# A change to a kernel

A Trainium2 kernel in Tile for eight cores. Each change is traced through the code before it is run; then its result is given, and at the end why.

## The inputs

From the reference program:

~~~python
kernel_name = 'mk_xattn_ffn_d1_seqx_r2_a7e938'
~~~

The reference program's inputs, by name, type and shape, before any split over the cores:

~~~text
x: bfloat16 [8, 1024, 512]
ctx_1024: bfloat16 [8, 64, 512]
L0_xattn_Wq: bfloat16 [512, 512]
L0_xattn_bq: bfloat16 [512]
L0_xattn_Wk: bfloat16 [512, 512]
L0_xattn_bk: bfloat16 [512]
L0_xattn_Wv: bfloat16 [512, 512]
L0_xattn_bv: bfloat16 [512]
L0_xattn_Wo: bfloat16 [512, 512]
L0_xattn_bo: bfloat16 [512]
L0_ffn_w_freq_real: bfloat16 [512, 512]
L0_ffn_w_freq_imag: bfloat16 [512, 512]
L0_ffn_bias: bfloat16 [512]
~~~

## The kernel

This version passes the check below.

~~~python
import re
import ml_dtypes
import numpy as np
from concourse import bass, mybir
from concourse.libnrt import ArmIdentity, get_fabric
BF = mybir.dt.bfloat16
F32 = mybir.dt.float32
ET = mybir.EngineType
AF = mybir.ActivationFunctionType
OP = mybir.AluOpType
D = 512
ISQ = 1.0 / float(np.sqrt(32.0))
WS = ("Wq", "Wk", "Wv", "Wo")
PE_COL = 1.0 / 1950
R_LO, R_HI = 1e-30, 1e20
XN_ENG = {"DVE": 0.33}
def input_shard_spec():
    return {"L0_xattn_" + k: (("core_a", "core_b"), "hbm") for k in WS}
def rank0_of(arm):
    base = arm.logical - arm.logical % 8
    for k in range(128):
        a = ArmIdentity(k, n=128)
        if a.logical == base:
            return a.pa
def dft_tables():
    n = np.arange(D)
    ang = 2.0 * np.pi * (np.outer(n, n) % D) / D
    c, s = np.cos(ang), np.sin(ang)
    c1, s1 = c.copy(), s.copy()
    c1[0], s1[0] = 0.0, 0.0
    f1 = np.zeros((8, 128, 4, 192))
    for r in range(8):
        rows = np.array([t * 128 + 16 * r + i for t in range(4) for i in range(16)])
        blk = np.concatenate([c1[:, rows], s1[:, rows], -c1[:, rows]], axis=1)
        f1[r] = blk.reshape(4, 128, 192).transpose(1, 0, 2)
    f2 = np.concatenate([c[:, 0:257], s[:, 1:256]], axis=1).reshape(4, 128, D).transpose(1, 0, 2) / D
    return f1.astype(ml_dtypes.bfloat16), f2.astype(ml_dtypes.bfloat16)
class Op:
    def __init__(self, name, engs, fn, deps=(), prio=0.0, ready=0.0, alloc=None, uses=()):
        self.name, self.engs, self.fn, self.prio, self.ready = name, engs, fn, prio, ready
        self.deps, self.alloc, self.uses = list(deps), alloc, list(uses)
PR = {"T": 5.56, "st": 2.11, "xT": -16.61, "q": 7.42, "s": 4.48, "av": 16.65, "aT": -45.39, "wo": -8.62,
      "x1": 14.55, "f": 7.25, "fT": 1.7, "guard": 63.79, "v": -16.25, "A": 2.54, "M": -8.6, "c1": 0.4,
      "c2": -9.75, "c3": 16.18, "c4": 16.29, "c5": 13.47, "f3": 3.11, "f4": 8.54, "f5": 22.02, "f6": -17.76,
      "a6": -1.06, "a7": 31.47, "bias": 0.43, "win": 0.03}
CHUNKS = [(0, 2), (2, 2), (4, 1), (5, 1), (6, 1), (7, 1)]
FIRST = {"warm": -20, "ctx": -8.4, "bq": -8.4, "k": -7}
def priority(name, p):
    m = re.match(r"(warm|ctx|bqe?|ke?|ve?|Ae?|Mall|Me?|guard|[wt]W[qkvo]|bW|tW|loads|st|rs|xn|xT|xb|qe|q|s|ex|"
                 r"av|nm|aT|wo|re|sb|rb|xc|x1T|fi|f)(\d*)e?\d?$", name)
    g, d = m.group(1), m.group(2)
    if g == "guard":
        return p["guard"]
    if g[1:] in WS or g == "tW" or g in ("bW", "loads"):
        return -10.0
    if g in ("warm", "ctx", "bq", "bqe", "k", "ke", "v", "ve", "A", "Ae", "M", "Me", "Mall"):
        k = {"bqe": "bq", "ke": "k", "ve": "v", "Ae": "A", "Me": "M", "Mall": "M"}.get(g, g)
        return FIRST.get(k, p.get(k)) + (0.1 * int(d) if g == "A" else 0.0)
    if g in ("st", "xn", "xT", "xb"):
        c = next(i for i, (j0, n) in enumerate(CHUNKS) if j0 <= int(d[0]) < j0 + n)
    elif g in ("rs", "q", "qe", "s", "ex"):
        c = int(d[0])
    if g in ("st", "xn", "xT", "rs", "q", "qe", "s", "ex", "xb"):
        base = CHUNKS[c][0] * p["T"] + p.get(f"c{c}", 0.0)
        if g in ("st", "rs", "xn"):
            return base + p["st"] + (-7 if c == 0 else 0) + (0.5 if g == "xn" else 0)
        if g == "xT":
            return base + p["xT"] + (-7 if c == 0 else 0)
        if g == "xb":
            return base + 8
        if g in ("q", "qe"):
            return base + p["q"] + int(d[1]) + (-7.6 if c == 0 else 0)
        return base + p["s"] + 0.5 * int(d[1])
    j = int(d[0])
    base = j * p["T"] + p.get(f"a{j}", 0.0)
    if g in ("f", "fi"):
        return j * p["fT"] + p["f"] + p.get(f"f{j}", 0.0)
    return base + p[{"nm": "av", "re": "wo", "sb": "x1", "rb": "x1", "xc": "x1", "x1T": "x1"}.get(g, g)] + \
        (0.5 if g == "xc" else 0.0)
def list_schedule(ops, bufs, p=PR, lat=0.2):
    window, users = p["win"], {}
    for o in ops:
        o.prio = priority(o.name, p)
        for k in o.uses:
            users.setdefault(k, []).append(o.name)
    free, done, on, owner, order = {}, {}, {}, {p: [] for p in bufs}, []
    left = list(ops)
    while left:
        cands = []
        for o in left:
            if not all(d in done for d in o.deps):
                continue
            t_res = 0.0
            if o.alloc:
                pool, key = o.alloc
                if len(owner[pool]) >= bufs[pool]:
                    old = users[owner[pool][-bufs[pool]]]
                    if any(u not in done for u in old):
                        continue
                    t_res = max(done[u] for u in old) + lat
            for e, cost in o.engs.items():
                t = max([free.get(e, 0.0), o.ready, t_res] + [done[d] + (lat if on[d] != e else 0.0) for d in o.deps])
                bias = p["bias"] if len(o.engs) > 1 and e == "DVE" else 0.0
                cands.append((t, t + cost, o.prio, t + cost + bias, o, e))
        assert cands, [o.name for o in left]
        best = {}
        for c in cands:
            o = c[4]
            if o.name not in best or c[3] < best[o.name][3]:
                best[o.name] = c
        cands = list(best.values())
        t0 = min(c[0] for c in cands)
        e0 = min((c for c in cands if c[0] == t0), key=lambda c: c[2])[5]
        t, end, _, _, o, e = min((c for c in cands if c[5] == e0 and c[0] <= t0 + window), key=lambda c: (c[2], c[0]))
        free[e], done[o.name], on[o.name] = end, end, e
        if o.alloc:
            owner[o.alloc[0]].append(o.alloc[1])
        order.append((o, e, t))
        left.remove(o)
    return order
def kernel(tc, ins, outs):
    nc = tc.nc
    out = outs[0]
    x = ins["x"]
    ctx = ins["ctx_1024"]
    fab = get_fabric()
    f1_np, f2_np = dft_tables()
    ident_d = nc.inline_tensor(np.eye(128).astype(ml_dtypes.bfloat16), name="ident_c")
    f1_d = nc.inline_tensor(f1_np.reshape(8, 128, 768), name="f1_c")
    f2_d = nc.inline_tensor(f2_np.reshape(128, 2048), name="f2_c")
    pid = nc.partition_id([ET.SP])
    with (
        tc.sbuf_pool(name="const", bufs=1) as cp,
        tc.sbuf_pool(name="work", bufs=4) as wp,
        tc.sbuf_pool(name="slow", bufs=1) as zp,
        tc.psum_pool(name="psm", bufs=5) as psm,
        tc.psum_pool(name="psw", bufs=1) as psw,
        tc.psum_pool(name="psa", bufs=1) as psa,
    ):
        ident = cp.tile([128, 128], BF, name="ident")
        wn = {k: cp.tile([128, 256], BF, name=f"n{k}") for k in WS}
        ws = {k: cp.tile([128, 2, 128], BF, name=f"s{k}") for k in WS}
        ctxn = cp.tile([64, D], BF, name="ctxn")
        xp = [cp.tile([128, 1, D], BF, name=f"x{j}") for j in range(2)]
        xp += [cp.tile([128, 2, D], BF, name=f"xp{c}") for c in range(1, 4)]
        xt = [xp[0][:, 0, :], xp[1][:, 0, :]] + [xp[2 + c][:, u, :] for c in range(3) for u in range(2)]
        wr = cp.tile([128, 4, D], BF, name="wr")
        wi = cp.tile([128, 4, D], BF, name="wi")
        f1 = cp.tile([128, 4, 192], BF, name="f1")
        f2 = cp.tile([128, 4, D], BF, name="f2")
        brow = {k: cp.tile([1, D], BF, name="b" + k) for k in ("bq", "bv")}
        bbc = {k: cp.tile([128, D], BF, name="b" + k) for k in ("bo", "fb")}
        def wload(eng, k):
            eng.dma_start(out=wn[k][:], in_=ins["L0_xattn_" + k][:, :])
        def xload(eng, i):
            n = 1 if i < 2 else 2
            j = i if i < 2 else 2 * (i - 1)
            eng.dma_start(out=xp[i][:], in_=x[bass.ds(pid, 1), j * 128:(j + n) * 128, :].rearrange("a (c p) i -> p (a c) i", p=128))
        def row(nm):
            return ins[nm][:].rearrange("(a n) -> a n", a=1)
        nc.scalar.dma_start(out=ident[:], in_=ident_d[:, :])
        wload(nc.scalar, "Wq")
        wload(nc.scalar, "Wk")
        wload(nc.gpsimd, "Wv")
        wload(nc.gpsimd, "Wo")
        for k in ("bq", "bv"):
            nc.gpsimd.dma_start(out=brow[k][:], in_=row("L0_xattn_" + k))
        xload(nc.sync, 0)
        xload(nc.sync, 1)
        nc.sync.dma_start(out=ctxn[:], in_=ctx[bass.ds(pid, 1), :, :].rearrange("a k d -> k (a d)"))
        xload(nc.sync, 2)
        def late_loads(e):
            def load(out, in_):
                d = nc.sync.dma_start(out=out, in_=in_)
                for k in WS:
                    tc.add_manual_dep(d.ins, evac[k].ins.name,
                                      mybir.DependencyInfo(mybir.DependencyClass.Sync, mybir.DependencyReason.DATA),
                                      reason="the weights go first")
            def fl(t, name):
                load(t[:], ins[name][:, :].rearrange("(c p) i -> p c i", p=128))
            def xl(i):
                j = 2 * (i - 1)
                load(xp[i][:], x[bass.ds(pid, 1), j * 128:(j + 2) * 128, :].rearrange("a (c p) i -> p (a c) i", p=128))
            load(f1[:].rearrange("p a b -> p (a b)"), f1_d[bass.ds(pid, 1), :, :].rearrange("a p f -> p (a f)"))
            fl(wr, "L0_ffn_w_freq_real")
            fl(wi, "L0_ffn_w_freq_imag")
            load(bbc["bo"][:], row("L0_xattn_bo").to_broadcast([128, D]))
            load(f2[:].rearrange("p a b -> p (a b)"), f2_d[:, :])
            xl(3)
            load(bbc["fb"][:], row("L0_ffn_bias").to_broadcast([128, D]))
            xl(4)
        nc.scalar.preload_act_table_set("natural_log_exp_and_others")
        eps = cp.tile([128, 1], F32, name="eps")
        nc.gpsimd.memset(eps[:], 1e-5)
        ones = cp.tile([1, 128], BF, name="ones")
        nc.gpsimd.memset(ones[:], 1.0)
        junk = cp.tile([128, D], BF, name="junk")
        warm = cp.tile([128, D], BF, name="warm")
        nc.vector.memset(warm[:], 0.0)
        kbd = cp.tile([128, 4, 2, 128], BF, name="kbd")
        nc.vector.memset(kbd[:], 0.0)
        vbd = cp.tile([128, 8, 66], BF, name="vbd")
        nc.vector.memset(vbd[:], 0.0)
        nc.vector.memset(vbd[0:64, :, 32:33], 1.0)
        nc.vector.memset(vbd[64:128, :, 65:66], 1.0)
        Mall = cp.tile([128, 4, D], BF, name="Mall")
        mine = cp.tile([64, D], BF, name="mine")
        stage = [cp.tile([128, D], BF, name=f"st{j}") for j in range(8)]
        land = cp.tile([128, 7, 8, D], BF, name="land")
        xb = [cp.tile([128, D], BF, name=f"xb{j}") for j in range(8)]
        wT = {k: cp.tile([128, 4, 2, 2, 128], BF, name="t" + k) for k in WS}
        ctxT = cp.tile([128, 4, 2, 64], BF, name="ctxT")
        bqc = cp.tile([128, 4], F32, name="bqc")
        AT = cp.tile([128, 4, 128], BF, name="AT")
        ps, sb, evac = {}, {}, {}
        ops = []
        def new(pool, key, shape, dt):
            if pool == "psa":
                ps[key] = psa.tile(shape, dt, name="psa_t")
                return ps[key]
            n = int(np.prod(shape[1:]))
            ap = psm.tile([128, D], F32, name="psm_t")[:]
            if dt == BF:
                ap = ap.bitcast(BF)
            ap = ap[0:shape[0], 0:n]
            if len(shape) == 3:
                ap = ap.rearrange("p (a b) -> p a b", a=shape[1])
            ps[key] = ap
            return ap
        def add(name, engs, cost, fn, deps=(), prio=0.0, ready=0.0, alloc=None, uses=()):
            if isinstance(engs, str):
                engs = {engs: cost}
            if alloc:
                alloc = (alloc, name)
                uses = [name] + list(uses)
            ops.append(Op(name, engs, fn, deps, prio, ready, alloc, uses))
        def move(e, o, i):
            return nc.vector.tensor_copy(o, i) if e == "DVE" else nc.scalar.copy(o, i)
        EVB = {"DVE": 0.34, "ACT": 0.48}
        def transpose_op(name, rows, dst, deps, prio, ready=0.0, cols=128):
            def pe(e):
                t = new("psm", name, [128, 4, cols], BF)
                for i, r in enumerate(rows()):
                    nc.tensor.transpose(t[:, i, :], r, ident[0:cols, 0:cols])
            add(name, "PE", cols * 4 * PE_COL, pe, deps, prio, ready, alloc="psm")
            add(name + "e", EVB, 0, lambda e: move(e, dst(), ps[name][:]), [name], prio, uses=[name])
        def warm_pe(e, n=6):
            t = psw.tile([128, D], F32, name="psw_t")
            for _ in range(n):
                nc.tensor.matmul(t[:], lhsT=warm[:, 0:128], rhs=warm[:], start=True, stop=True)
        add("warm0", "PE", 2.7, warm_pe, [], -20, 0.4)
        add("warm1", "PE", 1.0, lambda e: warm_pe(e, 4), ["wWo"], -20)
        add("warm2", "PE", 0.45, lambda e: warm_pe(e, 2), ["xT0"], -20)
        for w, k in enumerate(WS):
            def w_pe(e, k=k):
                t = new("psm", "w" + k, [128, 2, 128], BF)
                for i in range(2):
                    nc.tensor.transpose(t[:, i, :], wn[k][:, i * 128:(i + 1) * 128], ident[:])
            add("w" + k, "PE", 0.22, w_pe, [], ready=(3.1, 3.3, 3.8, 4.4)[w], alloc="psm")
            add("w" + k + "e", {"DVE": .22, "ACT": .33}, 0,
                lambda e, k=k: evac.__setitem__(k, move(e, ws[k][:], ps["w" + k])), ["w" + k], uses=["w" + k])
        def w_bcast(e):
            with tc.collective(replica_groups=[list(range(8))], shared_outs=[wT[k][:] for k in WS], sems=4) as cc:
                incs = [cc.remote_dma_broadcast_einops(wT[k][:].rearrange("p a b t o -> p (a b) (t o)"),
                                                       ws[k][:].rearrange("p t o -> p (t o)"), remote_sem=cc.sems[n],
                                                       repeat="R p f -> S p R f") for n, k in enumerate(WS)]
                for n, k in enumerate(WS):
                    cc.wait_inc(cc.sems[n], incs[n], acquire=[wT[k][:]])
        add("bW", "POOL", 0.2, w_bcast, ["w" + k + "e" for k in WS])
        for n, k in enumerate(WS):
            add("t" + k, "DMA", 1.45 if n else 1.2, lambda e: None, ["t" + WS[n - 1] if n else "bW"])
        add("loads", "SP", 0.0, late_loads, ["w" + k + "e" for k in WS])
        add("tW", "POOL", 0.1, lambda e: None, ["tWo"])
        def ctx_pe(e):
            t = new("psm", "ctx", [128, 4, 64], BF)
            for i in range(4):
                nc.tensor.transpose(t[:, i, :], ctxn[:, i * 128:(i + 1) * 128], ident[0:64, 0:64])
        add("ctx", "PE", 0.22, ctx_pe, [], -8.4, 4.8, alloc="psm")
        add("ctxe0", {"ACT": .28}, 0, lambda e: move(e, ctxT[:, :, 0, :], ps["ctx"][:]), ["ctx"], -9, uses=["ctx"])
        add("ctxe1", {"ACT": .28}, 0, lambda e: move(e, ctxT[:, :, 1, :], ps["ctx"][:]), ["ctx"], -9, uses=["ctx"])
        def bq_pe(e):
            t = new("psm", "bq", [128, 4], F32)
            for i in range(4):
                nc.tensor.matmul(t[:, i:i + 1], lhsT=brow["bq"][:, i * 128:(i + 1) * 128], rhs=ones[:, 0:1],
                                 start=True, stop=True)
        add("bq", "PE", 0.18, bq_pe, [], -8.4, 4.8, alloc="psm")
        add("bqe", "DVE", 0.1, lambda e: nc.vector.tensor_copy(bqc[:], ps["bq"][:]), ["bq"], -9, uses=["bq"])
        def k_pe(e):
            t = new("psm", "k", [128, 4, 64], F32)
            for o in range(4):
                for i in range(4):
                    nc.tensor.matmul(t[:, o, :], lhsT=wT["Wk"][:, o, i // 2, i % 2, :], rhs=ctxT[:, i, 0, :],
                                     start=(i == 0), stop=(i == 3))
        def k_evac(hs):
            def fn(e):
                for h in hs:
                    dst = kbd[32 * h:32 * h + 32, :, h // 2, (h % 2) * 64:(h % 2) * 64 + 64]
                    src = ps["k"][32 * h:32 * h + 32, :, :]
                    if e == "ACT":
                        nc.scalar.mul(dst, src, ISQ)
                    else:
                        nc.vector.tensor_scalar(dst, src, ISQ, None, OP.mult)
            return fn
        add("k", "PE", 0.6, k_pe, ["ctxe0"] + ["tWk"], -7, alloc="psm")
        add("ke0", "DVE", 0.7, k_evac((0, 2)), ["k"], -7, uses=["k"])
        add("ke1", "ACT", 0.75, k_evac((1, 3)), ["k"], -7, uses=["k"])
        def v_pe(e):
            t = new("psm", "v", [128, D], F32)
            for i in range(4):
                nc.tensor.matmul(t[:], lhsT=ctxT[:, i, :, :].rearrange("p a k -> p (a k)"), rhs=wT["Wv"][:, :, i // 2, i % 2, :],
                                 start=(i == 0), stop=False)
            nc.tensor.matmul(t[:], lhsT=ones[:], rhs=brow["bv"][:], start=False, stop=True)
        def v_src(h):
            return ps["v"][64 * h:64 * h + 64].rearrange("p (u a d) -> p u a d", u=8, a=2)[:, :, h, :]
        add("v", "PE", 2560 * PE_COL, v_pe, ["ctxe0", "ctxe1"] + ["tWv"], 5, alloc="psm")
        add("ve0", EVB, 0, lambda e: move(e, vbd[0:64, :, 0:32], v_src(0)), ["v"], 5, uses=["v"])
        add("ve1", EVB, 0, lambda e: move(e, vbd[64:128, :, 33:65], v_src(1)), ["v"], 5, uses=["v"])
        def spec1(k):
            def fn(e):
                if k == 0:
                    new("psm", "A0", [128, 4, 128], F32)
                for d in range(4):
                    nc.tensor.matmul(ps["A0"][:, k, :], lhsT=wr[:, d, k * 128:(k + 1) * 128], rhs=f1[:, d, 0:128],
                                     start=(d == 0), stop=False)
                for d in range(4):
                    nc.tensor.matmul(ps["A0"][:, k, :], lhsT=wi[:, d, k * 128:(k + 1) * 128], rhs=f1[:, d, 64:192],
                                     start=False, stop=(d == 3))
            return fn
        for k in range(4):
            add(f"A{k}", "PE", 1024 * PE_COL, spec1(k), [f"A{k - 1}"] if k else [], 6 + .1 * k, 15.1,
                alloc=None if k else "psm", uses=[] if not k else ["A0"])
        add("Ae", {"DVE": .6, "ACT": .48}, 0, lambda e: move(e, AT[:], ps["A0"][:]), ["A3"], 6, uses=["A0"])
        def spec2(e):
            t = new("psm", "M", [64, D], F32)
            for a, (lo, hi) in enumerate(((0, 257), (257, 512))):
                for k in range(4):
                    nc.tensor.matmul(t[:, lo:hi], lhsT=AT[:, k, a * 64:(a + 1) * 64], rhs=f2[:, k, lo:hi],
                                     start=(k == 0), stop=(k == 3))
        qs = cp.tile([64, 256], F32, name="qs")
        def spec_e(e):
            p = ps["M"]
            nc.vector.tensor_copy(qs[:, 0:255], p[:, 257:512])
            nc.vector.tensor_copy(mine[:, 0:257:256], p[:, 0:257:256])
            nc.vector.tensor_tensor(mine[:, 1:256], p[:, 1:256], qs[:, 0:255], OP.add)
            nc.vector.tensor_tensor(mine[:, 511:256:-1], p[:, 1:256], qs[:, 0:255], OP.subtract)
        def bcast(e):
            with tc.collective(replica_groups=[list(range(8))], shared_outs=[Mall[:]], sems=1) as cc:
                inc = cc.remote_dma_broadcast_einops(Mall[:], mine[:], remote_sem=cc.sems[0],
                                                     repeat="R (t i) c -> S (R i) t c",
                                                     sizes={"t": 4, "i": 16})
                cc.wait_inc(cc.sems[0], inc, acquire=[Mall[:]])
        add("M", "PE", 2048 * PE_COL, spec2, ["Ae"], 6, 16.9, alloc="psm")
        add("Me", "DVE", 1.12, spec_e, ["M"], 6, uses=["M"])
        add("Mall", "POOL", 3.2, bcast, ["Me"], 6)
        XREADY = (3.5, 4.3, 5.5, 5.5, 17.6, 17.6, 19.0, 19.0)
        T = 4.7
        CH = list(CHUNKS)
        chunk_of = {j0 + u: (c, u) for c, (j0, n) in enumerate(CH) for u in range(n)}
        def st1(e, c, u, j):
            st = wp.tile([128, 6], F32, name="st")
            nc.vector.bn_stats(st[:], xt[j])
            nc.vector.bn_aggr(sb["mv", c][:, u, :], st[:])
        def rs1(e, c, lo, hi):
            rs = sb["rs", c][:, lo:hi, :]
            nc.scalar.activation(rs, sb["mv", c][:, lo:hi, 1:2], AF.Ln, bias=eps[:])
            nc.scalar.activation(rs, rs, AF.Exp, scale=-0.5)
        def xn(e, c, u, j):
            sb["xn", j] = wp.tile([128, D], BF, name="xn")
            eng = nc.vector if e == "DVE" else nc.gpsimd
            eng.tensor_scalar(sb["xn", j][:], xt[j], sb["mv", c][:, u, 0:1], sb["rs", c][:, u, :],
                              OP.subtract, OP.mult)
        def xb_f(e, j):
            nc.gpsimd.tensor_tensor(xb[j][:], xt[j], bbc["bo"][:], OP.add)
        def q_pe(e, c, n, h):
            t = new("psm", f"q{c}{h}", [128, 2, n], F32)
            for a in range(2):
                o = 2 * h + a
                for i in range(4):
                    nc.tensor.matmul(t[:, a, :], lhsT=wT["Wq"][:, o, i // 2, i % 2, :],
                                     rhs=sb["xT", c][:, i, :], start=(i == 0), stop=(i == 3))
        def q_ev(e, c, n, h):
            t, d = ps[f"q{c}{h}"], sb["qT", c][:, 2 * h:2 * h + 2, :]
            if e == "DVE":
                nc.vector.tensor_tensor(d, t, bqc[:, 2 * h:2 * h + 2].unsqueeze(2).to_broadcast([128, 2, n]), OP.add)
            else:
                for a in range(2):
                    nc.scalar.activation(d[:, a, :], t[:, a, :], AF.Identity, bias=bqc[:, 2 * h + a:2 * h + a + 1])
        def s_pe(e, c, n, o, w):
            t = new("psm", f"s{c}{o}", [128, 2 * w, n], F32)
            for a in range(2 * w):
                nc.tensor.matmul(t[:, a, :], lhsT=kbd[:, o + a // 2, a % 2, :], rhs=sb["qT", c][:, o + a // 2, :],
                                 start=True, stop=True)
        def s_ex(e, c, o, w):
            nc.scalar.activation(sb["ex", c][:, 2 * o:2 * o + 2 * w, :], ps[f"s{c}{o}"], AF.Exp)
        for c, (j0, nt) in enumerate(CH):
            b, n = j0 * T, nt * 128
            bl, bq_ = (-7, -7.6) if c == 0 else (b, b)
            sb["mv", c] = cp.tile([128, nt, 2], F32, name=f"mv{c}")
            sb["rs", c] = cp.tile([128, nt, 1], F32, name=f"rs{c}")
            sb["xT", c] = cp.tile([128, 4, n], BF, name=f"xT{c}")
            sb["qT", c] = cp.tile([128, 4, n], BF, name=f"qT{c}")
            sb["ex", c] = cp.tile([128, 8, n], BF, name=f"ex{c}")
            for u in range(nt):
                j = j0 + u
                add(f"st{j}", "DVE", 0.8, lambda e, c=c, u=u, j=j: st1(e, c, u, j), ["xn1"] if j > 1 else [], bl - 3, XREADY[j])
                add(f"xn{j}", XN_ENG, 0, lambda e, c=c, u=u, j=j: xn(e, c, u, j), [f"rs{c}" + (str(u) if c == 0 else "")], bl - 2.5)
                add(f"xb{j}", "POOL", 1.35, lambda e, j=j: xb_f(e, j), [], b + 8, max(XREADY[j], 15.6))
                transpose_op(f"xT{j}",
                             lambda j=j: [sb["xn", j][:, i * 128:(i + 1) * 128] for i in range(4)],
                             lambda c=c, u=u: sb["xT", c][:, :, u * 128:u * 128 + 128], [f"xn{j}"], bl - 1.5)
            if c == 0:
                for u in range(2):
                    add(f"rs{c}{u}", "ACT", 0.43, lambda e, c=c, u=u: rs1(e, c, u, u + 1), [f"st{u}"])
            else:
                add(f"rs{c}", "ACT", 0.43, lambda e, c=c, nt=nt: rs1(e, c, 0, nt), [f"st{j0 + u}" for u in range(nt)])
            for h in range(2):
                add(f"q{c}{h}", "PE", 8 * n * PE_COL, lambda e, c=c, n=n, h=h: q_pe(e, c, n, h),
                    [f"xT{j0 + u}e" for u in range(nt)] + ["tWq"], bq_ + h, alloc="psm")
                add(f"qe{c}{h}", {"DVE": .06 + .27 * nt, "ACT": .4 + .16 * nt}, 0,
                    lambda e, c=c, n=n, h=h: q_ev(e, c, n, h), [f"q{c}{h}", "bqe"], bq_ + h, uses=[f"q{c}{h}"])
            w = 2 // nt
            for o in range(0, 4, w):
                add(f"s{c}{o}", "PE", 2 * w * n * PE_COL, lambda e, c=c, n=n, o=o, w=w: s_pe(e, c, n, o, w),
                    [f"qe{c}{o // 2}", "ke0", "ke1"], b + 1 + o * .5, alloc="psm")
                add(f"ex{c}{o}", "ACT", 0.48, lambda e, c=c, o=o, w=w: s_ex(e, c, o, w),
                    [f"s{c}{o}"], b + 1 + o * .5, uses=[f"s{c}{o}"])
        def av(e, j):
            t = new("psa", f"av{j}", [128, 2, 512], F32)
            c, o = chunk_of[j][0], chunk_of[j][1] * 128
            for u in range(8):
                nc.tensor.matmul(t[:, u // 4, (u % 4) * 66:(u % 4) * 66 + 66], lhsT=sb["ex", c][:, u, o:o + 128],
                                 rhs=vbd[:, u, :], start=True, stop=True)
        rcs = cp.tile([128, 8, 2, 8], F32, name="rcs")
        okl = cp.tile([128, 128], F32, name="okl")
        okh = cp.tile([128, 128], F32, name="okh")
        nok = cp.tile([128, 1], F32, name="nok")
        bad = cp.tile([128, 1], F32, name="bad")
        landb = cp.tile([128, 7], F32, name="landb")
        badb = cp.tile([128, 8], BF, name="badb")
        nc.gpsimd.memset(landb[:], 0.0)
        def norm(e, j):
            pv = ps[f"av{j}"][:, :, 0:264].rearrange("p a (h e) -> p a h e", e=33)
            rc = rcs[:, j, :, :].unsqueeze(3)
            nc.vector.reciprocal(rc, pv[:, :, :, 32:33])
            at = sb["at", j] = wp.tile([128, D], BF, name="at")
            nc.vector.tensor_tensor(at[:].rearrange("p (a h e) -> p a h e", a=2, h=8), pv[:, :, :, 0:32],
                                    rc.to_broadcast([128, 2, 8, 32]), OP.mult)
        def wo(e, j):
            t = new("psm", f"wo{j}", [128, D], F32)
            for i in range(4):
                nc.tensor.matmul(t[:], lhsT=sb["aT", j][:, i, :], rhs=wT["Wo"][:, :, i // 2, i % 2, :], start=(i == 0), stop=(i == 3))
        def resid(e, j):
            sb["x1", j] = wp.tile([128, D], BF, name="x1")
            sm = sb["sm", j] = wp.tile([128, 1], F32, name="sm")
            nc.vector.scalar_tensor_tensor(sb["x1", j][:], ps[f"wo{j}"][:], 1.0, xb[j][:], OP.mult, OP.add, accum_out=sm[:])
        def x1b(e, j):
            sb["x1b", j] = wp.tile([128, D], BF, name="x1b")
            nc.vector.tensor_tensor(sb["x1b", j][:], sb["x1", j][:], bbc["fb"][:], OP.add)
        def rs2(e, j):
            rs = sb["rs2", j] = wp.tile([128, 1], F32, name="rs2")
            em = wp.tile([128, 1], F32, name="em")
            sq = wp.tile([128, 1], F32, name="sq")
            nc.scalar.activation(em[:], sb["sm", j][:], AF.Square, scale=1.0 / D)
            nc.scalar.activation(em[:], em[:], AF.Identity, scale=-1.0, bias=eps[:])
            nc.scalar.activation(junk[:], sb["x1", j][:], AF.Square, accum_out=sq[:])
            nc.scalar.activation(rs[:], sq[:], AF.Ln, scale=1.0 / D, bias=em[:])
            nc.scalar.activation(rs[:], rs[:], AF.Exp, scale=-0.5)
        def tr_dst(nm, j):
            sb[nm, j] = wp.tile([128, 4, 128], BF, name=nm)
            return sb[nm, j][:]
        def parts(j):
            return [(0, 512)] if j < 6 else [(0, 256), (256, 512)]
        def ffn(e, j, lo, hi):
            t = new("psm", f"f{j}{lo}", [128, D], F32)
            for i in range(4):
                nc.tensor.matmul(t[:, lo:hi], lhsT=sb["x1T", j][:, i, :], rhs=Mall[:, i, lo:hi], start=(i == 0), stop=(i == 3))
        def final(e, j, lo, hi):
            nc.vector.scalar_tensor_tensor(stage[j][:, lo:hi], ps[f"f{j}{lo}"][:, lo:hi], sb["rs2", j][:],
                                           sb["x1b", j][:, lo:hi], OP.mult, OP.add)
        for j in range(8):
            b, c = j * T + 4, chunk_of[j][0]
            add(f"av{j}", "PE", 528 * PE_COL, lambda e, j=j: av(e, j), ["ve0", "ve1"] + [f"ex{c}{o}" for o in range(0, 4, 2 // CH[c][1])],
                b, alloc="psa")
            add(f"nm{j}", "DVE", 0.89, lambda e, j=j: norm(e, j), [f"av{j}"], b, uses=[f"av{j}"])
            transpose_op(f"aT{j}", lambda j=j: [sb["at", j][:, i * 128:(i + 1) * 128] for i in range(4)],
                         lambda j=j: tr_dst("aT", j), [f"nm{j}"], b + 1)
            add(f"wo{j}", "PE", 2048 * PE_COL, lambda e, j=j: wo(e, j), [f"aT{j}e"] + ["tWo"],
                b + 2, alloc="psm")
            add(f"re{j}", "DVE", 0.62, lambda e, j=j: resid(e, j), [f"wo{j}", f"xb{j}"], b + 2, uses=[f"wo{j}"])
            add(f"rb{j}", "ACT", 1.25, lambda e, j=j: rs2(e, j), [f"re{j}"], b + 3)
            add(f"xc{j}", "DVE", 0.34, lambda e, j=j: x1b(e, j), [f"re{j}"], b + 3.5)
            transpose_op(f"x1T{j}", lambda j=j: [sb["x1", j][:, i * 128:(i + 1) * 128] for i in range(4)],
                         lambda j=j: tr_dst("x1T", j), [f"re{j}"], b + 3)
            for lo, hi in parts(j):
                add(f"f{j}{lo}", "PE", 4 * (hi - lo) * PE_COL, lambda e, j=j, lo=lo, hi=hi: ffn(e, j, lo, hi),
                    [f"x1T{j}e", "Mall"], b + 4, alloc="psm")
                add(f"fi{j}{lo}", "DVE", 0.1 + 0.56 * (hi - lo) / 512, lambda e, j=j, lo=lo, hi=hi: final(e, j, lo, hi),
                    [f"f{j}{lo}", f"rb{j}", f"xc{j}"], b + 4, uses=[f"f{j}{lo}"])
        def guard(e):
            rv = rcs[:].rearrange("p j a h -> p (j a h)")
            nc.vector.tensor_scalar(okl[:], rv, R_LO, None, OP.is_ge)
            nc.vector.scalar_tensor_tensor(okh[:], rv, R_HI, okl[:], OP.is_le, OP.mult)
            nc.vector.tensor_reduce(nok[:], okh[:], mybir.AxisListType.X, OP.add)
            nc.vector.tensor_scalar(bad[:], nok[:], -1.0, 128.0, OP.mult, OP.add)
            nc.vector.tensor_copy(badb[:, 7:8], bad[:])
        add("guard", "DVE", 1.2, guard, ["nm7"], 7 * T + 7.2)
        order = list_schedule(ops, {"psm": 5, "psa": 1})
        with tc.manual_schedule(engines={ET.PE, ET.DVE, ET.Activation, ET.Pool}):
            for o, e, t in order:
                o.fn(e)
        ends = {o.name: t + o.engs[e] for o, e, t in order}
        pieces = sorted(((j, lo, hi) for j in range(8) for lo, hi in parts(j)), key=lambda q: ends[f"fi{q[0]}{q[1]}"])
        flag_at = sum(ends[f"fi{j}{lo}"] < ends["guard"] + 0.3 for j, lo, hi in pieces)
        with tc.collective(replica_groups=[list(range(8))], shared_outs=[land[:], landb[:]], sems=len(pieces) + 1) as cc:
            sems = cc.sems
            for arm in tc.SwitchCoreId(engines=[ET.Pool], n=128):
                r = arm.logical % 8
                d = rank0_of(arm)
                if r != 0:
                    m = fab.get_dma_mask(arm.pa.rid, int(arm.pa.se_id), d.rid, int(d.se_id))
                    for n, (j, lo, hi) in enumerate(pieces + [(None, 0, 0)]):
                        if n == flag_at:
                            cc.remote_dma(landb[:, r - 1:r], bad[:], remote_sem=sems[-1],
                                          pid=d.pnc, routing_id=d.rid, dma_engine_mask=m)
                        if j is None:
                            break
                        cc.remote_dma(land[:, r - 1, j, lo:hi], stage[j][:, lo:hi], remote_sem=sems[n],
                                      pid=d.pnc, routing_id=d.rid, dma_engine_mask=m)
                else:
                    cc.wait_entry_barrier(synchronizes=[land[:], landb[:]])
                    for n, (j, lo, hi) in enumerate(pieces + [(None, 0, 0)]):
                        if n == flag_at:
                            cc.wait_inc(sems[-1], 80, acquire=[landb[:]])
                        if j is None:
                            break
                        cc.wait_inc(sems[n], 80, acquire=[land[:, :, j, lo:hi]])
        for arm in tc.SwitchCoreId(engines=[ET.SP], n=128):
            if arm.logical % 8 == 0:
                for j, lo, hi in pieces:
                    nc.sync.dma_start(out=out[0, j * 128:(j + 1) * 128, lo:hi], in_=stage[j][:, lo:hi])
                    nc.sync.dma_start(out=out[1:8, j * 128:(j + 1) * 128, lo:hi].rearrange("b p d -> p b d"),
                                      in_=land[:, :, j, lo:hi])
        onec = cp.tile([128, 1], BF, name="onec")
        nc.gpsimd.memset(onec[:], 1.0)
        nc.vector.tensor_copy(badb[:, 0:7], landb[:])
        pf = psm.tile([128, D], F32, name="psm_t")
        nc.tensor.matmul(pf[0:1, 0:8], lhsT=onec[:], rhs=badb[:], start=True, stop=True)
        cnt = cp.tile([1, 1], F32, name="cnt")
        flag = cp.tile([1, 1], mybir.dt.int32, name="flag")
        nc.vector.tensor_reduce(cnt[:], pf[0:1, 0:8], mybir.AxisListType.X, OP.add)
        nc.vector.tensor_scalar(flag[:], cnt[:], 0.0, None, OP.is_gt)
        unsafe = nc.values_load(flag[0:1, 0:1], engines=[ET.SP, ET.PE, ET.DVE, ET.Activation, ET.Pool], min_val=0, max_val=1)
        with tc.If(unsafe > 0):
            with tc.For_i(0, 8, 1) as bi:
                nc.sync.dma_start(out=ctxn[:], in_=ctx[bass.ds(bi, 1), :, :].rearrange("a k d -> k (a d)"))
                ctx_pe("")
                for a in range(2):
                    nc.vector.tensor_copy(ctxT[:, :, a, :], ps["ctx"])
                k_pe("")
                k_evac((0, 1, 2, 3))("DVE")
                v_pe("")
                nc.vector.tensor_copy(vbd[0:64, :, 0:32], v_src(0))
                nc.vector.tensor_copy(vbd[64:128, :, 33:65], v_src(1))
                with tc.For_i(0, 1024, 128) as ti:
                    xz = xp[0][:, 0, :]
                    nc.sync.dma_start(out=xz, in_=x[bass.ds(bi, 1), bass.ds(ti, 128), :].rearrange("a p i -> p (a i)"))
                    xt[0] = xz
                    CH[0] = (0, 1)
                    for k in ("xT", "qT", "ex"):
                        sb[k, 0] = sb[k, 5]
                    st1("DVE", 0, 0, 0)
                    st1("DVE", 0, 1, 0)
                    rs1("ACT", 0, 0, 2)
                    xn("DVE", 0, 0, 0)
                    xb_f("POOL", 0)
                    def flip(dst, src):
                        t = new("psm", "flip", [128, 4, 128], BF)
                        for i in range(4):
                            nc.tensor.transpose(t[:, i, :], src[:, i * 128:(i + 1) * 128], ident[:])
                        nc.vector.tensor_copy(dst, t)
                    flip(sb["xT", 0][:], sb["xn", 0][:])
                    for h in range(2):
                        q_pe("", 0, 128, h)
                        q_ev("ACT", 0, 128, h)
                    sc = psa.tile([128, 2, 512], F32, name="psa_t")
                    for o in range(4):
                        nc.tensor.matmul(sc[:, o // 2, (o % 2) * 256:(o % 2) * 256 + 256], lhsT=sb["qT", 0][:, o, :],
                                         rhs=kbd[:, o, :, :].rearrange("p a k -> p (a k)"), start=True, stop=True)
                    mx = zp.tile([128, 16], F32, name="mx")
                    sh = wr[:].rearrange("p a b -> p (a b)").bitcast(F32).rearrange("p (h k) -> p h k", k=64)
                    pz = wi[:].rearrange("p a b -> p (a b)")[:, 0:1024]
                    sv = sc[:].rearrange("p a (h k) -> p (a h) k", k=64)
                    nc.vector.tensor_reduce(mx[:], sv, mybir.AxisListType.X, OP.max)
                    nc.vector.tensor_tensor(sh, sv, mx[:].unsqueeze(2).to_broadcast([128, 16, 64]), OP.subtract)
                    nc.scalar.activation(pz, sh.rearrange("p h k -> p (h k)"), AF.Exp)
                    for g in range(2):
                        flip(sb["ex", 0][:, 4 * g:4 * g + 4, :], pz[:, g * 512:(g + 1) * 512])
                    av("", 0)
                    norm("", 0)
                    sb["aT", 0] = wp.tile([128, 4, 128], BF, name="aT")
                    flip(sb["aT", 0][:], sb["at", 0][:])
                    wo("", 0)
                    resid("", 0)
                    rs2("", 0)
                    x1b("", 0)
                    sb["x1T", 0] = wp.tile([128, 4, 128], BF, name="x1T")
                    flip(sb["x1T", 0][:], sb["x1", 0][:])
                    ffn("", 0, 0, 512)
                    oz = stage[0] = xp[1][:, 0, :]
                    final("", 0, 0, 512)
                    nc.sync.dma_start(out=out[bass.ds(bi, 1), bass.ds(ti, 128), :].rearrange("a p i -> p (a i)"), in_=oz)
~~~

## The check

Each version is built for the chip and then run in the instruction-level simulator with its race detector on. The run must end, and the outputs must be finite and agree with the reference within bounds. A version can fail by a data race, a semaphore race, a deadlock, NaN or inf, wrong values, a read of memory that it has not written, or a refusal by the build. The simulator fills memory that was never written with NaN and refuses most reads of bytes that still belong to an earlier tile. Tile gives a tile its slot at its first write; tiles of one tag take their slots in the order in which the code first writes them, while other ready work may be reordered; a deadlock over slots is found when the kernel is built.

## Change 1, to the kernel above

~~~diff
--- before.py
+++ after.py
@@ -43,7 +43,7 @@
       "x1": 14.55, "f": 7.25, "fT": 1.7, "guard": 63.79, "v": -16.25, "A": 2.54, "M": -8.6, "c1": 0.4,
       "c2": -9.75, "c3": 16.18, "c4": 16.29, "c5": 13.47, "f3": 3.11, "f4": 8.54, "f5": 22.02, "f6": -17.76,
       "a6": -1.06, "a7": 31.47, "bias": 0.43, "win": 0.03}
-CHUNKS = [(0, 2), (2, 2), (4, 1), (5, 1), (6, 1), (7, 1)]
+CHUNKS = [(0, 1), (1, 1), (2, 2), (4, 1), (5, 1), (6, 1), (7, 1)]
 FIRST = {"warm": -20, "ctx": -8.4, "bq": -8.4, "k": -7}
 def priority(name, p):
     m = re.match(r"(warm|ctx|bqe?|ke?|ve?|Ae?|Mall|Me?|guard|[wt]W[qkvo]|bW|tW|loads|st|rs|xn|xT|xb|qe|q|s|ex|"
@@ -63,13 +63,13 @@
     if g in ("st", "xn", "xT", "rs", "q", "qe", "s", "ex", "xb"):
         base = CHUNKS[c][0] * p["T"] + p.get(f"c{c}", 0.0)
         if g in ("st", "rs", "xn"):
-            return base + p["st"] + (-7 if c == 0 else 0) + (0.5 if g == "xn" else 0)
+            return base + p["st"] + (-7 if c < 2 else 0) + (0.5 if g == "xn" else 0)
         if g == "xT":
-            return base + p["xT"] + (-7 if c == 0 else 0)
+            return base + p["xT"] + (-7 if c < 2 else 0)
         if g == "xb":
             return base + 8
         if g in ("q", "qe"):
-            return base + p["q"] + int(d[1]) + (-7.6 if c == 0 else 0)
+            return base + p["q"] + int(d[1]) + (-7.6 if c < 2 else 0)
         return base + p["s"] + 0.5 * int(d[1])
     j = int(d[0])
     base = j * p["T"] + p.get(f"a{j}", 0.0)
@@ -168,7 +168,6 @@
         xload(nc.sync, 0)
         xload(nc.sync, 1)
         nc.sync.dma_start(out=ctxn[:], in_=ctx[bass.ds(pid, 1), :, :].rearrange("a k d -> k (a d)"))
-        xload(nc.sync, 2)
         def late_loads(e):
             def load(out, in_):
                 d = nc.sync.dma_start(out=out, in_=in_)
@@ -181,6 +180,7 @@
             def xl(i):
                 j = 2 * (i - 1)
                 load(xp[i][:], x[bass.ds(pid, 1), j * 128:(j + 2) * 128, :].rearrange("a (c p) i -> p (a c) i", p=128))
+            xl(2)
             load(f1[:].rearrange("p a b -> p (a b)"), f1_d[bass.ds(pid, 1), :, :].rearrange("a p f -> p (a f)"))
             fl(wr, "L0_ffn_w_freq_real")
             fl(wi, "L0_ffn_w_freq_imag")
@@ -250,7 +250,7 @@
                 nc.tensor.matmul(t[:], lhsT=warm[:, 0:128], rhs=warm[:], start=True, stop=True)
         add("warm0", "PE", 2.7, warm_pe, [], -20, 0.4)
         add("warm1", "PE", 1.0, lambda e: warm_pe(e, 4), ["wWo"], -20)
-        add("warm2", "PE", 0.45, lambda e: warm_pe(e, 2), ["xT0"], -20)
+        add("warm2", "PE", 0.45, lambda e: warm_pe(e, 2), ["wWo"], -20)
         for w, k in enumerate(WS):
             def w_pe(e, k=k):
                 t = new("psm", "w" + k, [128, 2, 128], BF)
@@ -352,7 +352,7 @@
         add("M", "PE", 2048 * PE_COL, spec2, ["Ae"], 6, 16.9, alloc="psm")
         add("Me", "DVE", 1.12, spec_e, ["M"], 6, uses=["M"])
         add("Mall", "POOL", 3.2, bcast, ["Me"], 6)
-        XREADY = (3.5, 4.3, 5.5, 5.5, 17.6, 17.6, 19.0, 19.0)
+        XREADY = (3.5, 4.1, 11.2, 11.2, 17.6, 17.6, 19.0, 19.0)
         T = 4.7
         CH = list(CHUNKS)
         chunk_of = {j0 + u: (c, u) for c, (j0, n) in enumerate(CH) for u in range(n)}
@@ -402,17 +402,13 @@
             sb["ex", c] = cp.tile([128, 8, n], BF, name=f"ex{c}")
             for u in range(nt):
                 j = j0 + u
-                add(f"st{j}", "DVE", 0.8, lambda e, c=c, u=u, j=j: st1(e, c, u, j), ["xn1"] if j > 1 else [], bl - 3, XREADY[j])
-                add(f"xn{j}", XN_ENG, 0, lambda e, c=c, u=u, j=j: xn(e, c, u, j), [f"rs{c}" + (str(u) if c == 0 else "")], bl - 2.5)
+                add(f"st{j}", "DVE", 0.8, lambda e, c=c, u=u, j=j: st1(e, c, u, j), ["xn0"] if j == 1 else ["xn1"] if j > 1 else [], bl - 3, XREADY[j])
+                add(f"xn{j}", XN_ENG, 0, lambda e, c=c, u=u, j=j: xn(e, c, u, j), [f"rs{c}"], bl - 2.5)
                 add(f"xb{j}", "POOL", 1.35, lambda e, j=j: xb_f(e, j), [], b + 8, max(XREADY[j], 15.6))
                 transpose_op(f"xT{j}",
                              lambda j=j: [sb["xn", j][:, i * 128:(i + 1) * 128] for i in range(4)],
                              lambda c=c, u=u: sb["xT", c][:, :, u * 128:u * 128 + 128], [f"xn{j}"], bl - 1.5)
-            if c == 0:
-                for u in range(2):
-                    add(f"rs{c}{u}", "ACT", 0.43, lambda e, c=c, u=u: rs1(e, c, u, u + 1), [f"st{u}"])
-            else:
-                add(f"rs{c}", "ACT", 0.43, lambda e, c=c, nt=nt: rs1(e, c, 0, nt), [f"st{j0 + u}" for u in range(nt)])
+            add(f"rs{c}", "ACT", 0.43, lambda e, c=c, nt=nt: rs1(e, c, 0, nt), [f"st{j0 + u}" for u in range(nt)])
             for h in range(2):
                 add(f"q{c}{h}", "PE", 8 * n * PE_COL, lambda e, c=c, n=n, h=h: q_pe(e, c, n, h),
                     [f"xT{j0 + u}e" for u in range(nt)] + ["tWq"], bq_ + h, alloc="psm")
@@ -567,10 +563,9 @@
                     xt[0] = xz
                     CH[0] = (0, 1)
                     for k in ("xT", "qT", "ex"):
-                        sb[k, 0] = sb[k, 5]
+                        sb[k, 0] = sb[k, 6]
                     st1("DVE", 0, 0, 0)
-                    st1("DVE", 0, 1, 0)
-                    rs1("ACT", 0, 0, 2)
+                    rs1("ACT", 0, 0, 1)
                     xn("DVE", 0, 0, 0)
                     xb_f("POOL", 0)
                     def flip(dst, src):
~~~

### Trace

1. The hunks in order.
- `CHUNKS`: chunk (0,2) becomes (0,1),(1,1), giving seven chunks; touches the shapes of `mv`, `rs`, `xT`, `qT`, `ex` and the op names.
- `priority`: the early bonus goes to `c < 2`; emission order only.
- `xload(nc.sync, 2)` is removed and `xl(2)` opens `late_loads`; touches `xp[2]`, that is `xt[2]`, `xt[3]`.
- `warm2` depends on `wWo` instead of `xT0`; pool `psw`.
- `XREADY[1..3]` become 4.1, 11.2, 11.2.
- `st1` gains `xn0`; `xn{j}` depends on `rs{c}`; the split `rs00`/`rs01` goes.
- Fallback branch: `sb[k, 6]`, one `st1` call, `rs1("ACT", 0, 0, 1)`.

2. Do all names resolve? `chunk_of` is 0→(0,0), 1→(1,0), 2→(2,0), 3→(2,1), 4→(3,0), 5→(4,0), 6→(5,0), 7→(6,0). `rs0` to `rs6` are each added once, and `xn{j}` names `rs{c}`. In `priority`, `rs6` parses as g="rs", d="6", `CHUNKS[6]` is (7,1), and `p.get("c6", 0.0)` supplies a default. `q61` and `s62` have the second digit that `int(d[1])` needs. The chain st0→rs0→xn0→st1→rs1→xn1→st2 has no cycle.

3. Shapes for c=0: nt=1, n=128, `w = 2 // nt` = 2, o in {0,2}. `q_pe` takes [128,2,128] fp32, 256 columns. `s_pe` takes [128,4,128], 512 columns, one 2 KiB bank, each matmul with `start=True, stop=True` on its own 128 columns. `s_ex` writes `ex[:, 0:4]` and `ex[:, 4:8]`. `av0` depends on `ex00`, `ex02` and reads `ex[:, u, 0:128]` for u=0..7, all written. For c=2: n=256, w=1, four score ops of [128,2,256]; `av3` reads columns 128:256, fed by `xT3e` at u=1. For c=6: as c=0, with tile 7. Every read lies inside written columns.

4. SBUF: two chunks of 128 columns replace one of 256, so the bytes of `xT`, `qT`, `ex` are unchanged; only two tiny tiles are added.

5. The moved load. `xl(2)`: j = 2·(2−1) = 2, rows 256:512 into `xp[2]` [128,2,512], the rows that `xload` used (n=2, j=2). The readers are `st2`, `st3`, `xn2`, `xn3`, `xb2`, `xb3`. None lists `loads` as a dependency, so the question is whether `loads` is emitted before them. `loads` needs the four `w..e` ops. `wWo` is ready at 4.4 and ends near 4.6, its evacuation ends near 5.1 to 5.5, so `loads` is a candidate near 5.3 to 5.7 on the otherwise free "SP". `list_schedule` takes `t0 = min(c[0] for c in cands)` and only candidates within `t0 + window` (0.03). `st2` cannot start before 11.2 and `xb2` not before `max(XREADY[j], 15.6)`.

Could the weight ops be held behind `psm` slots? The early allocations are `wWq`, `wWk`, `wWv`, `wWo`, `xT0`, `ctx`, `bq`, and the users of each need only their own producer. So `loads` is traced well before `st2`, the DMA write precedes the reads, and Tile puts the completion wait on them.

6. The waits on that DMA. `load` adds a dependency on `evac[k]` for all four k, which exist by then since `loads` depends on them. The evacuations need `wn` and `ident`, loaded from the scalar and gpsimd queues, and nothing from `xp[2]`; no cycle runs through SP. The removed `xload` carried no wait that another instruction relied on.

7. `warm2` after `wWo`: `warm1` and `warm2` each take a `psw_t` tile with `bufs=1`, written only by PE and read by nobody. The second waits for the release of the first, which depends on earlier PE matmuls alone. `warm` is set by `nc.vector.memset(warm[:], 0.0)` before the schedule.

8. Can `assert cands` fire? A `psm` slot is freed when its users are done. The only user that needs another allocation is `qe`, through `bqe`. `bq` is ready at 4.8, while `q00` needs `tWq`, at least 1.4 after the evacuations, so `bq` allocates first. `re{j}` needs `xb{j}`, which allocates nothing: `wo0` holds its slot until about 17.8, a stall and not a cycle. `fi` needs `rb` and `xc`, which need only `re`.

9. The `work` pool has `bufs=4` and is not modelled by `list_schedule`, while the engines keep the emitted order. A fifth tile of a tag written ahead of the first tile's reader could deadlock, if that reader stands behind the write on the same engine or depends on work behind it.
- `st`: written and read inside one op.
- `xn`, `at`, `aT`: the readers `xT`, `aT` carry offsets −16.61 and −45.39 and `wo` −8.62, and four further writes of the tag cost over 4 units of DVE time through their chains.
- `x1b`, `rs2`, `x1T`: released by `f0` and `fi0`, which need `Mall`. This is the tight case.

10. Timing that case in the model. `A0..A3` run 15.1–17.2, `Ae` to 17.9, `M` 18.1–19.2, `Me` 19.4–20.5. POOL runs `xb0..xb3` 15.6–21.0, then `Mall` (priority −8.6) 21.0–24.2, `f0` 24.4–25.5, `fi0` from 25.7. If `Me` slips and `xb4` goes first, `fi0` starts near 27.0. The fifth tile, with no contention at all: `st4` 17.6–18.4, `rs3` to 19.0, `xn4` 19.6, `xT4e` 20.6, `q` to 21.9, `ex` to 23.5, `av4` 24.0, `nm4` 25.1, `aT4e` 26.1, `wo4` 27.4, `re4` 28.2. The shifted keys also move tile 4 from `c2` = −9.75 to `c3` = 16.18, which pushes it later, and tiles 1 to 3 compete for DVE and PE in that window. A slot stall behind `wo0` could delay `A0`, but `xT4` and `q30` queue for the same slots. The estimate puts `fi0` ahead of `xc4`; the margin is a hand estimate of one to three units, not an exact run of the scheduler.

11. Fallback branch. `sb[k, 6]` is the tile-7 chunk, [128,4,128] and [128,8,128], matching `flip` and `q_pe("", 0, 128, h)`. `mv0` is now [128,1,2]: `st1("DVE", 0, 0, 0)` writes `[:, 0, :]`, `rs1` reads `[:, 0:1, 1:2]`, and `xn` reads u=0. The dropped call would have indexed u=1, out of range in the new shape. `av("", 0)` uses `chunk_of[0]` = (0,0), offset 0.

12. The final collective: `pieces` keeps ten entries, the increments of 80 are untouched, and `flag_at` lies in 0..10, which the loop with its sentinel covers. `guard` depends on `nm7` alone and reads all of `rcs`. With tile 7's chunk base at 38.9 against 46.8 for tile 6, could `guard` be emitted before `nm6`? `av7` has priority 38.9+31.47+16.65 = 87.0, against 48.9 for `av6` and 44.5 for `av5`, so it loses whenever both are ready. If `ex6x` finishes first, `av7` can still start early; `guard` (63.79) then yields to other DVE work only when that work is ready within 0.03. This stays a possible unwritten read of `rcs`, not shown to occur: DVE is crowded in that stretch with ops of lower priority number.

13. Weighing. No fault is certain. The riskiest new access is `bn_stats` on `xt[2]`, closed by `XREADY` 11.2 against `loads` near 5.5. Two schedule-dependent risks remain: `guard` ahead of a late `nm`, then a `work` slot deadlock. The forecast is a pass.

Verdict before the run: it passes the check (chance of passing: 74 in 100).

### Result

The version read memory that it had not written, or went out of bounds.

~~~text
concourse.bass_interp.WorkerFailure: Worker process crashed during simulation: 1 (exit code 1), 2 (exit code 1), 3 (exit code 1), 4 (exit code 1), 5 (exit code 1), 6 (exit code 1), 7 (exit code 1), 8 (exit code 1)
Worker 1 raised RuntimeError: Attempt to read data for sbuf tensor rcs_224 (id: 97) accessed memory that's partially uninitialized
(The other workers' errors are in this exception's `raised`, and on stderr.)
~~~

## Trying a fix

Step 12 names it: `rcs_224` is the tile `rcs`, all of which `guard` reads after `["nm7"]` alone. Another tile's `norm`, likely `nm6`, was emitted later under the shifted chunk keys. `guard` must name all eight `nm` ops; retuned priorities would only hide the missing dependency.

~~~diff
--- before.py
+++ after.py
@@ -500,5 +500,5 @@
             nc.vector.tensor_scalar(bad[:], nok[:], -1.0, 128.0, OP.mult, OP.add)
             nc.vector.tensor_copy(badb[:, 7:8], bad[:])
-        add("guard", "DVE", 1.2, guard, ["nm7"], 7 * T + 7.2)
+        add("guard", "DVE", 1.2, guard, [f"nm{j}" for j in range(8)], 7 * T + 7.2)
         order = list_schedule(ops, {"psm": 5, "psa": 1})
         with tc.manual_schedule(engines={ET.PE, ET.DVE, ET.Activation, ET.Pool}):
~~~

`list_schedule` now emits `guard` only after every slice `rcs[:, j]` is written, in whatever order the tiles end. No `nm` depends on `guard`, so no cycle arises. The emission up to the old place of `guard` is unchanged; the tail shifts, so the `work` slots could still bind there, and `flag_at` may rise, at most to 10, which the sentinel covers. No more tiles are allocated. A hidden later fault is the remaining risk. Chance of passing: 88 in 100.

The patched version passed the check.

The run confirms that the listed writers close the unwritten read, and that the shifted tail meets no slot deadlock; the patched version was not run on a chip. This is a cure: the read covers all eight slices, so each dependency is needed. It gives up only `guard`'s freedom to start before the last `norm`, and the whole change stays. Which `norm` came late remains an inference.

## Why change 1 failed

The deciding rule is in the code: `list_schedule` emits an op once its listed deps are done, and priority only ranks candidates within 0.03 of the earliest start. What protected `guard` before was likely the order of the chunk bases of tiles 5, 6 and 7: 43.98, 49.65, 52.39.

On a chip the early read would make `bad` follow stale bytes, missing a range check or taking the slow branch needlessly.

The trace in hindsight. Step 12 found the place but discounted it on a guess: "not shown to occur: DVE is crowded in that stretch with ops of lower priority number." It compared 38.9 with tile 6's 46.8, left out tile 5's 44.09, and never set these against the rising order of the passing kernel.

The code shows how narrow the cover is. `psa` has one slot, so if `av7` goes first, the next `av` waits for `nm7` plus 0.2, runs 528/1950 = 0.27, and its `nm` follows 0.2 later: at least 0.67 in all. `guard` is ready the moment `nm7` ends on the same engine.

Step 2 noted that `p.get("c6", 0.0)` "supplies a default" and treated it only as a name that resolves; that default is what puts tile 7's base below those of tiles 5 and 6. Step 13 kept `guard` as a remaining risk but forecast a pass, and named `xt[2]` as the riskiest new access, although that one had a margin of several units and `guard` had none shown.

To carry over. When a change renumbers chunks or shifts priority keys in a kernel that computes its own emission order, list every op that reads a tile written in slices by several ops and check that its deps reach all the writers, directly or through the deps of those ops. A dep on the highest index alone is enough where the writers are chained, as `Ae` on `A3` is here; without such a chain it holds only while the reader happens to be emitted after all the writers.
